# Seventh one-hot table lookup, on-chip zeroing of the first layer's padded weights, earlier weight splitting with finer waits, and a TensorE warm-up

A Trainium2 kernel in raw Bass, reviewed for correctness before it was run.

## The reference

~~~python
import numpy as np
import jax
import jax.numpy as jnp
def _softmax(x, axis=-1):
    return jax.nn.softmax(x, axis=axis)
def _gelu(x):
    return jax.nn.gelu(x, approximate=True)
def _silu(x):
    return jax.nn.silu(x)
def _sigmoid(x):
    return jax.nn.sigmoid(x)
def _layernorm(x, axis=-1, eps=1e-05):
    m = jnp.mean(x, axis=axis, keepdims=True)
    v = jnp.var(x, axis=axis, keepdims=True)
    return (x - m) / jnp.sqrt(v + eps)
def _scatter_add(tgt, idx, src, axis=0):
    return tgt.at[idx].add(src)
def _segment_sum(src, seg, n):
    return jax.ops.segment_sum(src, seg, n)
kernel_name = 'mk_dlrm_tower_d1_rec_r8_8940a3'
def setup_inputs(seed: int=0):
    np.random.seed(seed)
    _w = jnp.asarray
    def _rec_inputs():
        import jax
        import jax.numpy as jnp
        _tk = jax.random.key(seed)
        ids = jnp.stack([jax.random.randint(jax.random.fold_in(_tk, 200 + f), (512,), 0, v, jnp.int32) for f, v in enumerate([12500, 12500, 1250, 1250, 125000, 12500, 1000, 1250, 1000, 12500, 1250, 1000, 1250, 1000, 1000, 12500, 12500, 1000, 1000, 12500, 1000, 1250, 1250, 12500, 1250, 1000])], axis=1)
        tbl_0 = 0.05 * jax.random.normal(jax.random.fold_in(_tk, 500 + 0), (12500, 128), jnp.float32)
        tbl_1 = 0.05 * jax.random.normal(jax.random.fold_in(_tk, 500 + 1), (12500, 128), jnp.float32)
        tbl_2 = 0.05 * jax.random.normal(jax.random.fold_in(_tk, 500 + 2), (1250, 128), jnp.float32)
        tbl_3 = 0.05 * jax.random.normal(jax.random.fold_in(_tk, 500 + 3), (1250, 128), jnp.float32)
        tbl_4 = 0.05 * jax.random.normal(jax.random.fold_in(_tk, 500 + 4), (125000, 128), jnp.float32)
        tbl_5 = 0.05 * jax.random.normal(jax.random.fold_in(_tk, 500 + 5), (12500, 128), jnp.float32)
        tbl_6 = 0.05 * jax.random.normal(jax.random.fold_in(_tk, 500 + 6), (1000, 128), jnp.float32)
        tbl_7 = 0.05 * jax.random.normal(jax.random.fold_in(_tk, 500 + 7), (1250, 128), jnp.float32)
        tbl_8 = 0.05 * jax.random.normal(jax.random.fold_in(_tk, 500 + 8), (1000, 128), jnp.float32)
        tbl_9 = 0.05 * jax.random.normal(jax.random.fold_in(_tk, 500 + 9), (12500, 128), jnp.float32)
        tbl_10 = 0.05 * jax.random.normal(jax.random.fold_in(_tk, 500 + 10), (1250, 128), jnp.float32)
        tbl_11 = 0.05 * jax.random.normal(jax.random.fold_in(_tk, 500 + 11), (1000, 128), jnp.float32)
        tbl_12 = 0.05 * jax.random.normal(jax.random.fold_in(_tk, 500 + 12), (1250, 128), jnp.float32)
        tbl_13 = 0.05 * jax.random.normal(jax.random.fold_in(_tk, 500 + 13), (1000, 128), jnp.float32)
        tbl_14 = 0.05 * jax.random.normal(jax.random.fold_in(_tk, 500 + 14), (1000, 128), jnp.float32)
        tbl_15 = 0.05 * jax.random.normal(jax.random.fold_in(_tk, 500 + 15), (12500, 128), jnp.float32)
        tbl_16 = 0.05 * jax.random.normal(jax.random.fold_in(_tk, 500 + 16), (12500, 128), jnp.float32)
        tbl_17 = 0.05 * jax.random.normal(jax.random.fold_in(_tk, 500 + 17), (1000, 128), jnp.float32)
        tbl_18 = 0.05 * jax.random.normal(jax.random.fold_in(_tk, 500 + 18), (1000, 128), jnp.float32)
        tbl_19 = 0.05 * jax.random.normal(jax.random.fold_in(_tk, 500 + 19), (12500, 128), jnp.float32)
        tbl_20 = 0.05 * jax.random.normal(jax.random.fold_in(_tk, 500 + 20), (1000, 128), jnp.float32)
        tbl_21 = 0.05 * jax.random.normal(jax.random.fold_in(_tk, 500 + 21), (1250, 128), jnp.float32)
        tbl_22 = 0.05 * jax.random.normal(jax.random.fold_in(_tk, 500 + 22), (1250, 128), jnp.float32)
        tbl_23 = 0.05 * jax.random.normal(jax.random.fold_in(_tk, 500 + 23), (12500, 128), jnp.float32)
        tbl_24 = 0.05 * jax.random.normal(jax.random.fold_in(_tk, 500 + 24), (1250, 128), jnp.float32)
        tbl_25 = 0.05 * jax.random.normal(jax.random.fold_in(_tk, 500 + 25), (1000, 128), jnp.float32)
        _rk = jax.random.fold_in(_tk, 7)
        r_dense_features = -0.000520686 + 1.00062 * jax.random.normal(jax.random.fold_in(_rk, 101), (512, 128), jnp.float32)
        W_top1 = 0.0405887 * jax.random.normal(jax.random.fold_in(_tk, 801), (607, 512), jnp.float32)
        W_top2 = 0.0441942 * jax.random.normal(jax.random.fold_in(_tk, 802), (512, 256), jnp.float32)
        W_top3 = 0.0625 * jax.random.normal(jax.random.fold_in(_tk, 803), (256, 1), jnp.float32)
        b_top1 = jnp.zeros((512,), jnp.float32)
        b_top2 = jnp.zeros((256,), jnp.float32)
        return (r_dense_features, ids, tbl_0, tbl_1, tbl_2, tbl_3, tbl_4, tbl_5, tbl_6, tbl_7, tbl_8, tbl_9, tbl_10, tbl_11, tbl_12, tbl_13, tbl_14, tbl_15, tbl_16, tbl_17, tbl_18, tbl_19, tbl_20, tbl_21, tbl_22, tbl_23, tbl_24, tbl_25, W_top1, b_top1, W_top2, b_top2, W_top3)
    r_dense_features, ids, tbl_0, tbl_1, tbl_2, tbl_3, tbl_4, tbl_5, tbl_6, tbl_7, tbl_8, tbl_9, tbl_10, tbl_11, tbl_12, tbl_13, tbl_14, tbl_15, tbl_16, tbl_17, tbl_18, tbl_19, tbl_20, tbl_21, tbl_22, tbl_23, tbl_24, tbl_25, W_top1, b_top1, W_top2, b_top2, W_top3 = _rec_inputs()
    def _L0_rec_setup():
        import jax, jax.numpy as jnp
        import numpy as np
        NUM_SPARSE = 26
        EMBED_DIM = 128
        BATCH = 2048
        key = jax.random.key(seed)
        k1, k2 = jax.random.split(key)
        dense_features = jax.random.normal(k1, (BATCH, EMBED_DIM), dtype=jnp.float32)
        sparse_features = jax.random.normal(k2, (BATCH, NUM_SPARSE, EMBED_DIM), dtype=jnp.float32)
        return {'dense_features': dense_features, 'sparse_features': sparse_features}
    _L0_rec_all = _L0_rec_setup()
    _L0_rec_in = {k: v for k, v in _L0_rec_all.items() if k in ()}
    del _L0_rec_all
    return {'r_dense_features': r_dense_features, 'ids': ids, 'tbl_0': tbl_0, 'tbl_1': tbl_1, 'tbl_2': tbl_2, 'tbl_3': tbl_3, 'tbl_4': tbl_4, 'tbl_5': tbl_5, 'tbl_6': tbl_6, 'tbl_7': tbl_7, 'tbl_8': tbl_8, 'tbl_9': tbl_9, 'tbl_10': tbl_10, 'tbl_11': tbl_11, 'tbl_12': tbl_12, 'tbl_13': tbl_13, 'tbl_14': tbl_14, 'tbl_15': tbl_15, 'tbl_16': tbl_16, 'tbl_17': tbl_17, 'tbl_18': tbl_18, 'tbl_19': tbl_19, 'tbl_20': tbl_20, 'tbl_21': tbl_21, 'tbl_22': tbl_22, 'tbl_23': tbl_23, 'tbl_24': tbl_24, 'tbl_25': tbl_25, 'W_top1': W_top1, 'b_top1': b_top1, 'W_top2': W_top2, 'b_top2': b_top2, 'W_top3': W_top3}
def reference(r_dense_features, ids, tbl_0, tbl_1, tbl_2, tbl_3, tbl_4, tbl_5, tbl_6, tbl_7, tbl_8, tbl_9, tbl_10, tbl_11, tbl_12, tbl_13, tbl_14, tbl_15, tbl_16, tbl_17, tbl_18, tbl_19, tbl_20, tbl_21, tbl_22, tbl_23, tbl_24, tbl_25, W_top1, b_top1, W_top2, b_top2, W_top3):
    import jax
    import jax.numpy as jnp
    def _L0_rec_ref(dense_features, sparse_features):
        import jax, jax.numpy as jnp
        import numpy as np
        NUM_SPARSE = 26
        EMBED_DIM = 128
        BATCH = 2048
        F = NUM_SPARSE + 1
        combined = jnp.concatenate([dense_features[:, None, :], sparse_features], axis=1)
        interactions = jnp.einsum('bfd,bgd->bfg', combined, combined)
        iu, ju = jnp.triu_indices(F, k=1)
        interactions_flat = interactions[:, iu, ju]
        return jnp.concatenate([dense_features, interactions_flat], axis=1)
    e = jnp.stack([tbl_0[ids[:, 0]], tbl_1[ids[:, 1]], tbl_2[ids[:, 2]], tbl_3[ids[:, 3]], tbl_4[ids[:, 4]], tbl_5[ids[:, 5]], tbl_6[ids[:, 6]], tbl_7[ids[:, 7]], tbl_8[ids[:, 8]], tbl_9[ids[:, 9]], tbl_10[ids[:, 10]], tbl_11[ids[:, 11]], tbl_12[ids[:, 12]], tbl_13[ids[:, 13]], tbl_14[ids[:, 14]], tbl_15[ids[:, 15]], tbl_16[ids[:, 16]], tbl_17[ids[:, 17]], tbl_18[ids[:, 18]], tbl_19[ids[:, 19]], tbl_20[ids[:, 20]], tbl_21[ids[:, 21]], tbl_22[ids[:, 22]], tbl_23[ids[:, 23]], tbl_24[ids[:, 24]], tbl_25[ids[:, 25]]], axis=1)
    z = _L0_rec_ref(r_dense_features, e)
    z = z.reshape(z.shape[0], -1)
    h = jnp.concatenate([z, r_dense_features], axis=1)
    h = jnp.maximum(h @ W_top1 + b_top1, 0.0)
    h = jnp.maximum(h @ W_top2 + b_top2, 0.0)
    y = h @ W_top3
    return y
_drawn_inputs = setup_inputs
def setup_inputs(seed=0):
    import zlib
    import numpy as np
    out = dict(_drawn_inputs(seed))
    spreads = {'b_top1': (0.0, 0.1), 'b_top2': (0.0, 0.1)}
    factors = {}
    for name, (base, spread) in spreads.items():
        noise = np.random.default_rng([zlib.crc32(name.encode()), seed]).standard_normal(out[name].shape)
        drawn = base * np.exp(spread * noise) if base else spread * noise
        out[name] = jnp.asarray(drawn.astype(out[name].dtype))
    for name, factor in factors.items():
        out[name] = (out[name] * factor).astype(out[name].dtype)
    return out
~~~

## The kernel before

This version passed the check below.

~~~python
import concourse.bass as bass
from concourse import mybir
from concourse.alu_op_type import AluOpType
from contextlib import ExitStack
fp32 = mybir.dt.float32
fp32r = mybir.dt.float32r
i32 = mybir.dt.int32
ACT = mybir.ActivationFunctionType
BATCH, D, FIELDS = 512, 128, 26
NV = FIELDS + 1
TB = 128
TILES = BATCH // TB
N1, N2 = 512, 256
C1 = N1 // 128
QUADS, Q = 4, 32
SLOTS = NV - 1
ZC = -(-SLOTS // QUADS)
ZHALF = (ZC + 1) // 2
BIAS_ROW = Q * (SLOTS - QUADS * (ZC - 1))
GRP = 4
FOUR = Q * (QUADS - 1) + NV
VPAD = Q
SHARE = 125
PICKED = [13, 14, 17, 18, 20, 25]
NP = len(PICKED)
ACT_LOTS = [0] + [2] * (NP - 1)
BATCH_K = 8
GRAMS = TB // QUADS // BATCH_K
def runs(vectors):
    out = []
    for v in vectors:
        r = out[-1] if out else []
        if r and len(r) < GRP and (len(r) == 1 or v - r[-1] == r[1] - r[0]):
            r.append(v)
        else:
            out.append([v])
    return out
def span(run):
    return slice(run[0], run[-1] + 1, run[1] - run[0] if len(run) > 1 else 1)
GROUPS = runs([v for v in range(1, NV) if v - 1 not in PICKED])
NG = len(GROUPS)
EVEN, ODD = len(GROUPS[0::2]), len(GROUPS[1::2])
AFTER_PRODUCTS, IN_LAYER1, AFTER_LAYER1 = range(0, 2), range(2, 4), range(4, NG)
FIRST_TURNS = [[]] + [[m - 1] for m in range(1, NP - 2)] + [list(range(NP - 3, NG)), []]
WHOLE = [0] + [f + 1 for f in PICKED]
WHOLE_RUNS = runs(WHOLE)
GATHERED = sum(len(group) for group in GROUPS)
RING = 28
RING_OF = {v: n for n, v in enumerate(v for group in GROUPS for v in group)}
def place(t, v):
    return (t * GATHERED + RING_OF[v]) % RING
def last_turn(t, v):
    n = t * GATHERED + RING_OF[v] - RING
    if n < 0:
        return 0
    g = [g for g, group in enumerate(GROUPS) for _ in group][n % GATHERED]
    return n // GATHERED * NG + g + 1
def pair_row(i):
    return D + i * (NV - 1) - i * (i - 1) // 2
def chunk_rows(c):
    return BIAS_ROW + 1 if c == ZC - 1 else 128
W1_PIECES = [range(c, min(c + 2, ZC)) for c in range(0, ZC, 2)]
def slots_of(n):
    return range(QUADS * W1_PIECES[n][0], min(QUADS * (W1_PIECES[n][-1] + 1), SLOTS))
def dlrm_tower(nc, dense, ids, ids_by_field, tables, w1, b1, w2, b2, w3, out):
    LOTS = tables[PICKED[0]].shape[0] // SHARE
    DVE_LOTS = [LOTS - n for n in ACT_LOTS]
    for f in PICKED:
        assert LOTS * SHARE == tables[f].shape[0]
    with ExitStack() as ctx:
        def sb(name, shape, dt=fp32):
            return ctx.enter_context(nc.sbuf_tensor(name, shape, dt))
        def pb(name, shape):
            return ctx.enter_context(nc.psum_tensor(name, shape, fp32))
        def sem(name):
            return ctx.enter_context(nc.semaphore(name))
        idx = sb("idx", [TB, TILES, FIELDS], i32)
        idb = sb("idb", [128, 2, BATCH], i32)
        rowid = sb("rowid", [128, LOTS])
        minus_rowid = sb("minus_rowid", [128, LOTS])
        distance = sb("distance", [SHARE, max(ACT_LOTS), BATCH])
        raw = sb("raw", [SHARE, 2, LOTS, D])
        hi = sb("hi", [SHARE, 2, LOTS, D], fp32r)
        lo = sb("lo", [SHARE, 2, LOTS, D], fp32r)
        onehot = sb("onehot", [SHARE, 2, LOTS, BATCH], fp32r)
        whole = sb("whole", [D, 1 + NP, BATCH])
        drows = sb("drows", [TB, TILES, D])
        rows = sb("rows", [TB, RING, D])
        vecT = sb("vecT", [D, Q, QUADS, VPAD])
        dhi = sb("dhi", [D, TB], fp32r)
        dlo = sb("dlo", [D, TB], fp32r)
        pairs = sb("pairs", [128, ZC, TB])
        phi = sb("phi", [128, ZC, TB], fp32r)
        plo = sb("plo", [128, ZC, TB], fp32r)
        ident = sb("ident", [128, 128])
        zeros = sb("zeros", [128, N1])
        w1d = sb("w1d", [D, 2, N1])
        wdhi = sb("wdhi", [D, N1], fp32r)
        wdlo = sb("wdlo", [D, N1], fp32r)
        w1z = sb("w1z", [128, ZC, N1])
        wzhi = sb("wzhi", [128, ZC, N1], fp32r)
        wzlo = sb("wzlo", [128, ZC, N1], fp32r)
        w2s = sb("w2s", [128, C1, N2])
        b2s = sb("b2s", [128, N2])
        w3s = sb("w3s", [128, N2])
        h1 = sb("h1", [TB, C1, 128])
        h1T = sb("h1T", [128, C1, TB])
        h2 = sb("h2", [TB, N2])
        weighted = sb("weighted", [TB, N2])
        y = sb("y", [TB, TILES])
        turned = [pb(f"turned{k}", [128, GRP, TB]) for k in range(2)]
        gram = [pb(f"gram{k}", [128, BATCH_K, 128]) for k in range(2)]
        picked_acc = [gram[k][:, 0:GRP, :].rearrange("p a b -> p (a b)") for k in range(2)]
        h1p = pb("h1p", [TB, N1])
        h1Tp = pb("h1Tp", [128, C1, TB])
        h2p = h1Tp[:, 0:N2 // TB, :].rearrange("p a b -> p (a b)")
        ids_in = sem("ids_in")
        idb_in = [sem(f"idb_in{k}") for k in range(2)]
        table_in = [sem(f"table_in{k}") for k in range(2)]
        dense_in = sem("dense_in")
        zeros_ready = sem("zeros_ready")
        w1z_zero = [sem(f"w1z_zero{n}") for n in range(len(W1_PIECES))]
        w1z_in = [sem(f"w1z_in{n}") for n in range(len(W1_PIECES))]
        w1d_in = sem("w1d_in")
        small_in = sem("small_in")
        gathered = [[sem(f"gathered{k}_{g}") for g in range(NG)] for k in range(2)]
        ident_zero = sem("ident_zero")
        ident_ready = sem("ident_ready")
        rowid_ready = sem("rowid_ready")
        pads_zero = sem("pads_zero")
        w1d_added = sem("w1d_added")
        w1_hi = sem("w1_hi")
        w1_lo = sem("w1_lo")
        minus_ready = sem("minus_ready")
        distance_ready = sem("distance_ready")
        hi_ready = sem("hi_ready")
        lo_ready = sem("lo_ready")
        marked_dve = sem("marked_dve")
        marked_act = sem("marked_act")
        picked = sem("picked")
        dense_turned = sem("dense_turned")
        dense_kept = sem("dense_kept")
        kept = sem("kept")
        turn_done = sem("turn_done")
        vec_dve = sem("vec_dve")
        vec_act = sem("vec_act")
        spread = sem("spread")
        dhi_ready = sem("dhi_ready")
        dlo_ready = sem("dlo_ready")
        gram_done = sem("gram_done")
        pairs_dve = sem("pairs_dve")
        pairs_act = sem("pairs_act")
        phi_ready = sem("phi_ready")
        plo_ready = sem("plo_ready")
        h1_done = sem("h1_done")
        h1_ready = sem("h1_ready")
        h1T_done = sem("h1T_done")
        h1T_ready = sem("h1T_ready")
        h2_done = sem("h2_done")
        h2_ready = sem("h2_ready")
        y_ready = sem("y_ready")
        stored = sem("stored")
        block = ctx.enter_context(nc.Block())
        def parts(c):
            return slice(c[0], c[-1] + 1)
        @block.sync
        def _(sp):
            def load_table(m):
                f, k = PICKED[m], m % 2
                if m >= 2:
                    sp.wait_ge(lo_ready, m - 1)
                src = tables[f].rearrange("(p c) d -> p c d", c=LOTS)
                cut = SHARE - SHARE % 15
                for a, b in ((0, cut), (cut, SHARE)):
                    sp.dma_start(raw[a:b, k, :, :], src[a:b, :, :]).then_inc(table_in[k], 16)
            def load_ids(m):
                if m >= 2:
                    sp.wait_ge(marked_dve, sum(DVE_LOTS[:m - 1]))
                    if sum(ACT_LOTS[:m - 1]):
                        sp.wait_ge(marked_act, sum(ACT_LOTS[:m - 1]))
                f = PICKED[m]
                sp.dma_start(idb[:, m % 2, :],
                             ids_by_field[f:f + 1, :].to_broadcast([128, BATCH])).then_inc(idb_in[m % 2], 16)
            def clear_w1z(n):
                c = parts(W1_PIECES[n])
                sp.dma_start(w1z[:, c, :], zeros[:, :].unsqueeze(1).to_broadcast([128, c.stop - c.start, N1])
                             ).then_inc(w1z_zero[n], 16)
            def load_w1z(n):
                sp.wait_ge(w1z_zero[n], 16)
                for i in slots_of(n):
                    p = Q * (i % QUADS)
                    sp.dma_start(w1z[p + i + 1:p + NV, i // QUADS, :],
                                 w1[pair_row(i):pair_row(i) + NV - 1 - i, :]).then_inc(w1z_in[n], 16)
                if n == len(W1_PIECES) - 1:
                    sp.dma_start(w1z[BIAS_ROW:BIAS_ROW + 1, ZC - 1, :], b1).then_inc(w1z_in[n], 16)
            load_ids(0)
            sp.dma_start(idx[:, :, :], ids.rearrange("(t p) f -> p t f", p=TB)).then_inc(ids_in, 16)
            load_table(0)
            load_ids(1)
            load_table(1)
            sp.dma_start(drows[:, :, :], dense.rearrange("(t p) d -> p t d", p=TB)).then_inc(dense_in, 16)
            load_table(2)
            load_ids(2)
            sp.wait_ge(zeros_ready, 1)
            clear_w1z(0)
            clear_w1z(1)
            load_table(3)
            load_ids(3)
            sp.dma_start(w1d[:, 0, :], w1[0:D, :]).then_inc(w1d_in, 16)
            sp.dma_start(w1d[:, 1, :], w1[w1.shape[0] - D:, :]).then_inc(w1d_in, 16)
            clear_w1z(2)
            clear_w1z(3)
            for m in range(4, NP):
                load_table(m)
                load_ids(m)
                load_w1z(m - 4)
            for n in range(NP - 4, len(W1_PIECES)):
                load_w1z(n)
            sp.dma_start(w2s[:, :, :], w2.rearrange("(c p) n -> p c n", p=128)).then_inc(small_in, 16)
            sp.dma_start(b2s[:, :], b2.to_broadcast([128, N2])).then_inc(small_in, 16)
            sp.dma_start(w3s[:, :], w3.to_broadcast([128, N2])).then_inc(small_in, 16)
            sp.wait_ge(y_ready, TILES)
            sp.dma_start(out, y[:, :]).then_inc(stored, 16)
            sp.wait_ge(stored, 16)
        @block.gpsimd
        def _(pool):
            nc.gpsimd.iota(rowid[:, :], pattern=[[1, LOTS]], base=0, channel_multiplier=LOTS,
                           allow_small_or_imprecise_dtypes=True).then_inc(rowid_ready, 1)
            nc.gpsimd.memset(ident[:, :], 0.0).then_inc(ident_zero, 1)
            pool.wait_ge(ident_zero, 1)
            nc.gpsimd.affine_select(out=ident[:, :], in_=ident[:, :], compare_op=AluOpType.not_equal, fill=1.0,
                                    base=0, pattern=[[-1, 128]], channel_multiplier=1).then_inc(ident_ready, 1)
            nc.gpsimd.memset(zeros[:, :], 0.0).then_inc(zeros_ready, 1)
            pool.wait_ge(ids_in, 16)
            for t in range(TILES):
                for g, group in enumerate(GROUPS):
                    for v in group:
                        if last_turn(t, v):
                            pool.wait_ge(turn_done, last_turn(t, v))
                        pool.indirect_dma_start(rows[:, place(t, v), :], None, tables[v - 1][:, :],
                                                bass.IndirectOffsetOnAxis(ap=idx[:, t, v - 1:v], axis=0)
                                                ).then_inc(gathered[t % 2][g], 16)
        @block.tensor
        def _(pe):
            def pick(m):
                k = m % 2
                if m >= 2:
                    pe.wait_ge(kept, m - 1)
                pe.wait_ge(hi_ready, m + 1)
                for c in range(LOTS):
                    if c < DVE_LOTS[m]:
                        pe.wait_ge(marked_dve, sum(DVE_LOTS[:m]) + c + 1)
                    else:
                        pe.wait_ge(marked_act, sum(ACT_LOTS[:m]) + c - DVE_LOTS[m] + 1)
                    nc.tensor.matmul(picked_acc[k], hi[:, k, c, :], onehot[:, k, c, :], start=(c == 0), stop=False)
                pe.wait_ge(lo_ready, m + 1)
                for c in range(LOTS):
                    last = nc.tensor.matmul(picked_acc[k], lo[:, k, c, :], onehot[:, k, c, :],
                                            start=False, stop=(c == LOTS - 1))
                last.then_inc(picked, 1)
            def turn(t, g, free=True):
                group = GROUPS[g]
                pe.wait_ge(gathered[t % 2][g], (t // 2 + 1) * 16 * len(group))
                if free:
                    if g % 2 == 0:
                        pe.wait_ge(vec_dve, t * EVEN + g // 2)
                    else:
                        pe.wait_ge(vec_act, t * ODD + g // 2)
                for n, v in enumerate(group):
                    last = nc.tensor.transpose(turned[g % 2][:, n, :], rows[:, place(t, v), :], ident[:, :])
                last.then_inc(turn_done, 1)
            def products(t):
                pe.wait_ge(vec_dve, t * EVEN + EVEN)
                pe.wait_ge(vec_act, t * ODD + ODD)
                pe.wait_ge(spread, (t + 1) * len(WHOLE_RUNS))
                for n in range(GRAMS):
                    if n >= 2:
                        pe.wait_ge(pairs_dve, t * GRAMS + n - 1)
                        pe.wait_ge(pairs_act, t * GRAMS + n - 1)
                    for k in range(BATCH_K):
                        four = vecT[:, n * BATCH_K + k, :, :]
                        last = nc.tensor.matmul(gram[n % 2][0:FOUR, k, 0:QUADS * SLOTS],
                                                four.rearrange("p s v -> p (s v)")[:, 0:FOUR],
                                                four[:, :, 0:SLOTS], start=True, stop=True)
                    last.then_inc(gram_done, 1)
            def layer1(t, turns=()):
                pe.wait_ge(dhi_ready, t + 1)
                pe.wait_ge(dlo_ready, t + 1)
                nc.tensor.matmul(h1p[:, :], dhi[:, :], wdhi[:, :], start=True, stop=False)
                nc.tensor.matmul(h1p[:, :], dhi[:, :], wdlo[:, :], start=False, stop=False)
                nc.tensor.matmul(h1p[:, :], dlo[:, :], wdhi[:, :], start=False, stop=False)
                for half, chunks in enumerate((range(ZHALF), range(ZHALF, ZC))):
                    if half == 1:
                        for g in turns:
                            turn(t + 1, g)
                    pe.wait_ge(phi_ready, t * 2 + half + 1)
                    for c in chunks:
                        k = chunk_rows(c)
                        nc.tensor.matmul(h1p[:, :], phi[0:k, c, :], wzhi[0:k, c, :], start=False, stop=False)
                        nc.tensor.matmul(h1p[:, :], phi[0:k, c, :], wzlo[0:k, c, :], start=False, stop=False)
                    pe.wait_ge(plo_ready, t * 2 + half + 1)
                    for c in chunks:
                        k = chunk_rows(c)
                        last = nc.tensor.matmul(h1p[:, :], plo[0:k, c, :], wzhi[0:k, c, :],
                                                start=False, stop=(c == ZC - 1))
                last.then_inc(h1_done, 1)
            def turn_hidden(t):
                for n in range(C1):
                    if n % (C1 // 2) == 0:
                        pe.wait_ge(h1_ready, t * 2 + n // (C1 // 2) + 1)
                    if n == 0 and t > 0:
                        pe.wait_ge(h2_ready, t)
                    last = nc.tensor.transpose(h1Tp[:, n, :], h1[:, n, :], ident[:, :])
                last.then_inc(h1T_done, 1)
            def layer2(t):
                pe.wait_ge(h1T_ready, t + 1)
                for n in range(C1):
                    last = nc.tensor.matmul(h2p, h1T[:, n, :], w2s[:, n, :], start=(n == 0), stop=(n == C1 - 1))
                last.then_inc(h2_done, 1)
            pe.wait_ge(ident_ready, 1)
            for m in range(NP):
                pick(m)
                if m == 0:
                    pe.wait_ge(dense_in, 16)
                    for t in range(TILES):
                        last = nc.tensor.transpose(turned[1][:, t, :], drows[:, t, :], ident[:, :])
                    last.then_inc(dense_turned, 1)
                for g in FIRST_TURNS[m]:
                    if g == 1:
                        pe.wait_ge(dense_kept, 1)
                    turn(0, g, free=(g > 1))
            for t in range(TILES):
                more = t + 1 < TILES
                products(t)
                for g in AFTER_PRODUCTS if more else ():
                    turn(t + 1, g)
                if t == 0:
                    pe.wait_ge(w1_hi, 1 + len(W1_PIECES))
                    pe.wait_ge(w1_lo, 1 + len(W1_PIECES))
                    pe.wait_ge(small_in, 48)
                else:
                    layer2(t - 1)
                layer1(t, IN_LAYER1 if more else ())
                for g in AFTER_LAYER1 if more else ():
                    turn(t + 1, g)
                turn_hidden(t)
            layer2(TILES - 1)
        def pairs_copy(copy, s, n):
            for jm in range(QUADS):
                slots = len(range(jm, SLOTS, QUADS))
                a = s * SLOTS + jm
                last = copy(pairs[jm * Q:jm * Q + NV, 0:slots, s * Q + n * BATCH_K:s * Q + (n + 1) * BATCH_K],
                            gram[n % 2][s * Q:s * Q + NV, :, a:a + (slots - 1) * QUADS + 1:QUADS]
                            .rearrange("p k c -> p c k"))
            return last
        def vec_copy(copy, g):
            return copy(vecT[:, :, :, span(GROUPS[g])].rearrange("p k s v -> p v s k"),
                        turned[g % 2][:, 0:len(GROUPS[g]), :].rearrange("p v (s k) -> p v s k", k=Q))
        @block.vector
        def _(dve):
            def rest(out, whole_value, upper):
                return nc.vector.tensor_tensor(out, whole_value, upper.bitcast(fp32), AluOpType.subtract)
            def mark(m):
                k = m % 2
                dve.wait_ge(idb_in[k], 16 * (m // 2 + 1))
                if m >= 2:
                    dve.wait_ge(picked, m - 1)
                for c in range(DVE_LOTS[m]):
                    nc.vector.tensor_scalar(onehot[:, k, c, :], idb[0:SHARE, k, :], rowid[0:SHARE, c:c + 1],
                                            None, AluOpType.is_equal).then_inc(marked_dve, 1)
                dve.wait_ge(hi_ready, m + 1)
                rest(lo[:, k, :, :], raw[:, k, :, :], hi[:, k, :, :]).then_inc(lo_ready, 1)
            def w1_rest(n):
                c = parts(W1_PIECES[n])
                dve.wait_ge(w1_hi, n + 1)
                rest(wzlo[:, c, :], w1z[:, c, :], wzhi[:, c, :]).then_inc(w1_lo, 1)
                if n == len(W1_PIECES) - 1:
                    dve.wait_ge(w1_hi, n + 2)
                    rest(wdlo[:, :], w1d[:, 0, :], wdhi[:, :]).then_inc(w1_lo, 1)
            def group_copies(t, groups):
                for g in groups:
                    if g % 2 == 0:
                        dve.wait_ge(turn_done, t * NG + g + 1)
                        vec_copy(nc.vector.tensor_copy, g).then_inc(vec_dve, 1)
            def pair_copies(t):
                for n in range(GRAMS):
                    dve.wait_ge(gram_done, t * GRAMS + n + 1)
                    pairs_copy(nc.vector.tensor_copy, 0, n)
                    pairs_copy(nc.vector.tensor_copy, 1, n).then_inc(pairs_dve, 1)
                for half, c in enumerate((slice(0, ZHALF), slice(ZHALF, ZC))):
                    dve.wait_ge(phi_ready, t * 2 + half + 1)
                    rest(plo[:, c, :], pairs[:, c, :], phi[:, c, :]).then_inc(plo_ready, 1)
            def dense_rest(t):
                dve.wait_ge(dhi_ready, t + 1)
                rest(dlo[:, :], whole[:, 0, bass.ds(t * TB, TB)], dhi[:, :]).then_inc(dlo_ready, 1)
            def output(t):
                dve.wait_ge(h2_done, t + 1)
                nc.vector.tensor_tensor(h2[:, :], h2p, b2s[:, :], AluOpType.add).then_inc(h2_ready, 1)
                dve.wait_ge(h2_ready, t + 1)
                nc.vector.scalar_tensor_tensor(weighted[:, :], h2[:, :], 0.0, w3s[:, :], AluOpType.max, AluOpType.mult,
                                               accum_out=y[:, bass.ds(t, 1)]).then_inc(y_ready, 1)
            dve.wait_ge(rowid_ready, 1)
            mark(0)
            mark(1)
            nc.vector.memset(vecT[:, :, :, NV:VPAD], 0.0)
            nc.vector.memset(pairs[:, :, :], 0.0).then_inc(pads_zero, 1)
            dve.wait_ge(pads_zero, 1)
            nc.vector.memset(pairs[BIAS_ROW:BIAS_ROW + 1, ZC - 1, :], 1.0).then_inc(pads_zero, 1)
            for m in range(2, NP):
                mark(m)
                group_copies(0, FIRST_TURNS[m - 1])
            dve.wait_ge(w1d_in, 32)
            nc.vector.tensor_tensor(w1d[:, 0, :], w1d[:, 0, :], w1d[:, 1, :], AluOpType.add).then_inc(w1d_added, 1)
            for n in range(len(W1_PIECES)):
                w1_rest(n)
            dense_rest(0)
            pair_copies(0)
            with dve.Fori(0, TILES - 1) as t:
                group_copies(t + 1, range(NG))
                dense_rest(t + 1)
                pair_copies(t + 1)
                output(t)
            dve.wait_ge(y_ready, TILES - 1)
            output(TILES - 1)
        @block.scalar
        def _(act):
            def upper(m):
                k = m % 2
                act.wait_ge(table_in[k], 32 * (m // 2 + 1))
                if m >= 2:
                    act.wait_ge(picked, m - 1)
                nc.scalar.copy(hi[:, k, :, :], raw[:, k, :, :]).then_inc(hi_ready, 1)
                act.wait_ge(idb_in[k], 16 * (m // 2 + 1))
                mine, before = range(DVE_LOTS[m], LOTS), sum(ACT_LOTS[:m])
                if before:
                    act.wait_ge(marked_act, before)
                for n, c in enumerate(mine):
                    nc.scalar.activation(distance[:, n, :], idb[0:SHARE, k, :], ACT.Abs,
                                         bias=minus_rowid[0:SHARE, c:c + 1]).then_inc(distance_ready, 1)
                for n, c in enumerate(mine):
                    act.wait_ge(distance_ready, before + n + 1)
                    nc.scalar.activation(onehot[:, k, c, :], distance[:, n, :], ACT.Relu,
                                         bias=1.0, scale=-1.0).then_inc(marked_act, 1)
            def w1_upper(n):
                c = parts(W1_PIECES[n])
                act.wait_ge(w1z_in[n], 16 * (len(slots_of(n)) + (n == len(W1_PIECES) - 1)))
                nc.scalar.copy(wzhi[:, c, :], w1z[:, c, :]).then_inc(w1_hi, 1)
                if n == len(W1_PIECES) - 1:
                    act.wait_ge(w1d_added, 1)
                    nc.scalar.copy(wdhi[:, :], w1d[:, 0, :]).then_inc(w1_hi, 1)
            def keep(m):
                act.wait_ge(picked, m + 1)
                nc.scalar.copy(whole[:, 1 + m, :], picked_acc[m % 2]).then_inc(kept, 1)
            def spread_whole(t, which=range(len(WHOLE_RUNS))):
                for n in which:
                    run, at = WHOLE_RUNS[n], sum(len(r) for r in WHOLE_RUNS[:n])
                    nc.scalar.copy(vecT[:, :, :, span(run)].rearrange("p k s v -> p v s k"),
                                   whole[:, at:at + len(run), bass.ds(t * TB, TB)]
                                   .rearrange("p v (s k) -> p v s k", k=Q)).then_inc(spread, 1)
            def dense_upper(t):
                nc.scalar.copy(dhi[:, :], whole[:, 0, bass.ds(t * TB, TB)]).then_inc(dhi_ready, 1)
            def group_copies(t, groups):
                for g in groups:
                    if g % 2 == 1:
                        act.wait_ge(turn_done, t * NG + g + 1)
                        vec_copy(nc.scalar.copy, g).then_inc(vec_act, 1)
            def pair_copies(t):
                for n in range(GRAMS):
                    act.wait_ge(gram_done, t * GRAMS + n + 1)
                    pairs_copy(nc.scalar.copy, 2, n)
                    pairs_copy(nc.scalar.copy, 3, n).then_inc(pairs_act, 1)
                act.wait_ge(pairs_dve, t * GRAMS + GRAMS)
                act.wait_ge(pairs_act, t * GRAMS + GRAMS)
                for c in (slice(0, ZHALF), slice(ZHALF, ZC)):
                    nc.scalar.copy(phi[:, c, :], pairs[:, c, :]).then_inc(phi_ready, 1)
            def hidden(t):
                act.wait_ge(h1_done, t + 1)
                for half in range(2):
                    n = slice(half * C1 // 2, (half + 1) * C1 // 2)
                    nc.scalar.activation(h1[:, n, :], h1p[:, :].rearrange("b (n k) -> b n k", k=128)[:, n, :],
                                         ACT.Relu).then_inc(h1_ready, 1)
            def hidden_turned(t):
                act.wait_ge(h1T_done, t + 1)
                nc.scalar.copy(h1T[:, :, :], h1Tp[:, :, :]).then_inc(h1T_ready, 1)
            act.wait_ge(rowid_ready, 1)
            nc.scalar.mul(minus_rowid[:, :], rowid[:, :], -1.0).then_inc(minus_ready, 1)
            act.wait_ge(minus_ready, 1)
            upper(0)
            upper(1)
            for m in range(NP - 1):
                keep(m)
                if m == 0:
                    act.wait_ge(dense_turned, 1)
                    nc.scalar.copy(whole[:, 0, :], turned[1][:, :, :].rearrange("p a b -> p (a b)")
                                   ).then_inc(dense_kept, 1)
                group_copies(0, FIRST_TURNS[m])
                if m + 2 < NP:
                    upper(m + 2)
            w1_upper(0)
            w1_upper(1)
            act.wait_ge(kept, NP - 1)
            act.wait_ge(dense_kept, 1)
            act.wait_ge(pads_zero, 2)
            dense_upper(0)
            spread_whole(0, range(len(WHOLE_RUNS) - 1))
            keep(NP - 1)
            act.wait_ge(kept, NP)
            spread_whole(0, [len(WHOLE_RUNS) - 1])
            w1_upper(2)
            w1_upper(3)
            pair_copies(0)
            with act.Fori(0, TILES - 1) as t:
                spread_whole(t + 1)
                group_copies(t + 1, AFTER_PRODUCTS)
                group_copies(t + 1, IN_LAYER1)
                hidden(t)
                group_copies(t + 1, AFTER_LAYER1)
                hidden_turned(t)
                dense_upper(t + 1)
                pair_copies(t + 1)
            hidden(TILES - 1)
            hidden_turned(TILES - 1)
INPUTS = (["r_dense_features", "ids"] + [f"tbl_{f}" for f in range(FIELDS)]
          + ["W_top1", "b_top1", "W_top2", "b_top2", "W_top3"])
def kernel(**inputs):
    import numpy as np
    import concourse.bacc as bacc
    from concourse import mybir
    from concourse.bass_utils import run_bass_kernel_spmd as run
    nc = bacc.Bacc("TRN2", target_bir_lowering=False, num_devices=1)
    arrays, ap = {}, {}
    for name in INPUTS:
        a = np.asarray(inputs[name])
        if name in ("b_top1", "b_top2", "W_top3"):
            a = a.reshape(1, -1)
        a = np.ascontiguousarray(a)
        arrays["in_" + name] = a
        ap[name] = nc.dram_tensor("in_" + name, a.shape, mybir.dt.from_np(a.dtype), kind="ExternalInput").ap()
    arrays["in_ids_by_field"] = np.ascontiguousarray(arrays["in_ids"].T)
    ids_by_field = nc.dram_tensor("in_ids_by_field", (FIELDS, BATCH), mybir.dt.int32, kind="ExternalInput").ap()
    out = nc.dram_tensor("out_y", (TB, TILES), mybir.dt.float32, kind="ExternalOutput").ap()
    dlrm_tower(nc, ap["r_dense_features"], ap["ids"], ids_by_field, [ap[f"tbl_{f}"] for f in range(FIELDS)],
               ap["W_top1"], ap["b_top1"], ap["W_top2"], ap["b_top2"], ap["W_top3"], out)
    r = run(nc, [arrays], core_ids=[0])
    return r.results[0]["out_y"].T.reshape(BATCH, 1)
~~~

## The change

The change moves field 11, another 1000-row table, from the indirect gathers to the one-hot matmul path, leaving 19 gathered vectors per tile. The padded weight buffer `w1z` is now zeroed by a VectorE memset and a ScalarE copy, which replaces four broadcast DMAs and the `zeros` buffer. The dense part of `W_top1` is summed and split during the lookups, two weight remainders move between the first tile's pair copies, and TensorE waits for each half of the weights only where it uses them. A run of throwaway transposes at the start is meant to warm TensorE's clock.

~~~diff
--- before.py
+++ after.py
@@ -20,13 +20,16 @@
 GRP = 4
 FOUR = Q * (QUADS - 1) + NV
 VPAD = Q
 SHARE = 125
-PICKED = [13, 14, 17, 18, 20, 25]
+PICKED = [11, 13, 14, 17, 18, 20, 25]
 NP = len(PICKED)
 ACT_LOTS = [0] + [2] * (NP - 1)
 BATCH_K = 8
 GRAMS = TB // QUADS // BATCH_K
+W1D_AT = 4
+W1_BETWEEN = {1: 2, 2: 3}
+WARM_UP = 44
 def runs(vectors):
     out = []
     for v in vectors:
         r = out[-1] if out else []
@@ -92,9 +95,8 @@
         pairs = sb("pairs", [128, ZC, TB])
         phi = sb("phi", [128, ZC, TB], fp32r)
         plo = sb("plo", [128, ZC, TB], fp32r)
         ident = sb("ident", [128, 128])
-        zeros = sb("zeros", [128, N1])
         w1d = sb("w1d", [D, 2, N1])
         wdhi = sb("wdhi", [D, N1], fp32r)
         wdlo = sb("wdlo", [D, N1], fp32r)
         w1z = sb("w1z", [128, ZC, N1])
@@ -117,10 +119,10 @@
         ids_in = sem("ids_in")
         idb_in = [sem(f"idb_in{k}") for k in range(2)]
         table_in = [sem(f"table_in{k}") for k in range(2)]
         dense_in = sem("dense_in")
-        zeros_ready = sem("zeros_ready")
-        w1z_zero = [sem(f"w1z_zero{n}") for n in range(len(W1_PIECES))]
+        zeros_dve = sem("zeros_dve")
+        zeros_act = sem("zeros_act")
         w1z_in = [sem(f"w1z_in{n}") for n in range(len(W1_PIECES))]
         w1d_in = sem("w1d_in")
         small_in = sem("small_in")
         gathered = [[sem(f"gathered{k}_{g}") for g in range(NG)] for k in range(2)]
@@ -180,14 +182,11 @@
                         sp.wait_ge(marked_act, sum(ACT_LOTS[:m - 1]))
                 f = PICKED[m]
                 sp.dma_start(idb[:, m % 2, :],
                              ids_by_field[f:f + 1, :].to_broadcast([128, BATCH])).then_inc(idb_in[m % 2], 16)
-            def clear_w1z(n):
-                c = parts(W1_PIECES[n])
-                sp.dma_start(w1z[:, c, :], zeros[:, :].unsqueeze(1).to_broadcast([128, c.stop - c.start, N1])
-                             ).then_inc(w1z_zero[n], 16)
             def load_w1z(n):
-                sp.wait_ge(w1z_zero[n], 16)
+                sp.wait_ge(zeros_dve, 1)
+                sp.wait_ge(zeros_act, 1)
                 for i in slots_of(n):
                     p = Q * (i % QUADS)
                     sp.dma_start(w1z[p + i + 1:p + NV, i // QUADS, :],
                                  w1[pair_row(i):pair_row(i) + NV - 1 - i, :]).then_inc(w1z_in[n], 16)
@@ -200,17 +199,12 @@
             load_table(1)
             sp.dma_start(drows[:, :, :], dense.rearrange("(t p) d -> p t d", p=TB)).then_inc(dense_in, 16)
             load_table(2)
             load_ids(2)
-            sp.wait_ge(zeros_ready, 1)
-            clear_w1z(0)
-            clear_w1z(1)
             load_table(3)
             load_ids(3)
             sp.dma_start(w1d[:, 0, :], w1[0:D, :]).then_inc(w1d_in, 16)
             sp.dma_start(w1d[:, 1, :], w1[w1.shape[0] - D:, :]).then_inc(w1d_in, 16)
-            clear_w1z(2)
-            clear_w1z(3)
             for m in range(4, NP):
                 load_table(m)
                 load_ids(m)
                 load_w1z(m - 4)
@@ -229,9 +223,8 @@
             nc.gpsimd.memset(ident[:, :], 0.0).then_inc(ident_zero, 1)
             pool.wait_ge(ident_zero, 1)
             nc.gpsimd.affine_select(out=ident[:, :], in_=ident[:, :], compare_op=AluOpType.not_equal, fill=1.0,
                                     base=0, pattern=[[-1, 128]], channel_multiplier=1).then_inc(ident_ready, 1)
-            nc.gpsimd.memset(zeros[:, :], 0.0).then_inc(zeros_ready, 1)
             pool.wait_ge(ids_in, 16)
             for t in range(TILES):
                 for g, group in enumerate(GROUPS):
                     for v in group:
@@ -285,16 +278,22 @@
                     last.then_inc(gram_done, 1)
             def layer1(t, turns=()):
                 pe.wait_ge(dhi_ready, t + 1)
                 pe.wait_ge(dlo_ready, t + 1)
+                if t == 0:
+                    pe.wait_ge(w1_hi, 1)
+                    pe.wait_ge(w1_lo, 1)
                 nc.tensor.matmul(h1p[:, :], dhi[:, :], wdhi[:, :], start=True, stop=False)
                 nc.tensor.matmul(h1p[:, :], dhi[:, :], wdlo[:, :], start=False, stop=False)
                 nc.tensor.matmul(h1p[:, :], dlo[:, :], wdhi[:, :], start=False, stop=False)
                 for half, chunks in enumerate((range(ZHALF), range(ZHALF, ZC))):
                     if half == 1:
                         for g in turns:
                             turn(t + 1, g)
                     pe.wait_ge(phi_ready, t * 2 + half + 1)
+                    if t == 0:
+                        pe.wait_ge(w1_hi, 1 + len(W1_PIECES) * (half + 1) // 2)
+                        pe.wait_ge(w1_lo, 1 + len(W1_PIECES) * (half + 1) // 2)
                     for c in chunks:
                         k = chunk_rows(c)
                         nc.tensor.matmul(h1p[:, :], phi[0:k, c, :], wzhi[0:k, c, :], start=False, stop=False)
                         nc.tensor.matmul(h1p[:, :], phi[0:k, c, :], wzlo[0:k, c, :], start=False, stop=False)
@@ -313,12 +312,16 @@
                     last = nc.tensor.transpose(h1Tp[:, n, :], h1[:, n, :], ident[:, :])
                 last.then_inc(h1T_done, 1)
             def layer2(t):
                 pe.wait_ge(h1T_ready, t + 1)
+                if t == 0:
+                    pe.wait_ge(small_in, 48)
                 for n in range(C1):
                     last = nc.tensor.matmul(h2p, h1T[:, n, :], w2s[:, n, :], start=(n == 0), stop=(n == C1 - 1))
                 last.then_inc(h2_done, 1)
             pe.wait_ge(ident_ready, 1)
+            for n in range(WARM_UP):
+                nc.tensor.transpose(h1Tp[:, n % C1, :], ident[:, :], ident[:, :])
             for m in range(NP):
                 pick(m)
                 if m == 0:
                     pe.wait_ge(dense_in, 16)
@@ -333,13 +336,9 @@
                 more = t + 1 < TILES
                 products(t)
                 for g in AFTER_PRODUCTS if more else ():
                     turn(t + 1, g)
-                if t == 0:
-                    pe.wait_ge(w1_hi, 1 + len(W1_PIECES))
-                    pe.wait_ge(w1_lo, 1 + len(W1_PIECES))
-                    pe.wait_ge(small_in, 48)
-                else:
+                if t > 0:
                     layer2(t - 1)
                 layer1(t, IN_LAYER1 if more else ())
                 for g in AFTER_LAYER1 if more else ():
                     turn(t + 1, g)
@@ -364,30 +363,36 @@
                 k = m % 2
                 dve.wait_ge(idb_in[k], 16 * (m // 2 + 1))
                 if m >= 2:
                     dve.wait_ge(picked, m - 1)
+                if m == W1D_AT:
+                    dve.wait_ge(w1d_in, 32)
+                    nc.vector.tensor_tensor(w1d[:, 0, :], w1d[:, 0, :], w1d[:, 1, :], AluOpType.add
+                                            ).then_inc(w1d_added, 1)
                 for c in range(DVE_LOTS[m]):
                     nc.vector.tensor_scalar(onehot[:, k, c, :], idb[0:SHARE, k, :], rowid[0:SHARE, c:c + 1],
                                             None, AluOpType.is_equal).then_inc(marked_dve, 1)
                 dve.wait_ge(hi_ready, m + 1)
                 rest(lo[:, k, :, :], raw[:, k, :, :], hi[:, k, :, :]).then_inc(lo_ready, 1)
+            def w1d_rest():
+                dve.wait_ge(w1_hi, 1)
+                rest(wdlo[:, :], w1d[:, 0, :], wdhi[:, :]).then_inc(w1_lo, 1)
             def w1_rest(n):
                 c = parts(W1_PIECES[n])
-                dve.wait_ge(w1_hi, n + 1)
+                dve.wait_ge(w1_hi, n + 2)
                 rest(wzlo[:, c, :], w1z[:, c, :], wzhi[:, c, :]).then_inc(w1_lo, 1)
-                if n == len(W1_PIECES) - 1:
-                    dve.wait_ge(w1_hi, n + 2)
-                    rest(wdlo[:, :], w1d[:, 0, :], wdhi[:, :]).then_inc(w1_lo, 1)
             def group_copies(t, groups):
                 for g in groups:
                     if g % 2 == 0:
                         dve.wait_ge(turn_done, t * NG + g + 1)
                         vec_copy(nc.vector.tensor_copy, g).then_inc(vec_dve, 1)
-            def pair_copies(t):
+            def pair_copies(t, between={}):
                 for n in range(GRAMS):
                     dve.wait_ge(gram_done, t * GRAMS + n + 1)
                     pairs_copy(nc.vector.tensor_copy, 0, n)
                     pairs_copy(nc.vector.tensor_copy, 1, n).then_inc(pairs_dve, 1)
+                    if n in between:
+                        w1_rest(between[n])
                 for half, c in enumerate((slice(0, ZHALF), slice(ZHALF, ZC))):
                     dve.wait_ge(phi_ready, t * 2 + half + 1)
                     rest(plo[:, c, :], pairs[:, c, :], phi[:, c, :]).then_inc(plo_ready, 1)
             def dense_rest(t):
@@ -398,8 +403,9 @@
                 nc.vector.tensor_tensor(h2[:, :], h2p, b2s[:, :], AluOpType.add).then_inc(h2_ready, 1)
                 dve.wait_ge(h2_ready, t + 1)
                 nc.vector.scalar_tensor_tensor(weighted[:, :], h2[:, :], 0.0, w3s[:, :], AluOpType.max, AluOpType.mult,
                                                accum_out=y[:, bass.ds(t, 1)]).then_inc(y_ready, 1)
+            nc.vector.memset(w1z[:, 0:ZHALF, :], 0.0).then_inc(zeros_dve, 1)
             dve.wait_ge(rowid_ready, 1)
             mark(0)
             mark(1)
             nc.vector.memset(vecT[:, :, :, NV:VPAD], 0.0)
@@ -408,14 +414,13 @@
             nc.vector.memset(pairs[BIAS_ROW:BIAS_ROW + 1, ZC - 1, :], 1.0).then_inc(pads_zero, 1)
             for m in range(2, NP):
                 mark(m)
                 group_copies(0, FIRST_TURNS[m - 1])
-            dve.wait_ge(w1d_in, 32)
-            nc.vector.tensor_tensor(w1d[:, 0, :], w1d[:, 0, :], w1d[:, 1, :], AluOpType.add).then_inc(w1d_added, 1)
-            for n in range(len(W1_PIECES)):
-                w1_rest(n)
+            w1d_rest()
+            w1_rest(0)
+            w1_rest(1)
             dense_rest(0)
-            pair_copies(0)
+            pair_copies(0, W1_BETWEEN)
             with dve.Fori(0, TILES - 1) as t:
                 group_copies(t + 1, range(NG))
                 dense_rest(t + 1)
                 pair_copies(t + 1)
@@ -440,15 +445,15 @@
                 for n, c in enumerate(mine):
                     act.wait_ge(distance_ready, before + n + 1)
                     nc.scalar.activation(onehot[:, k, c, :], distance[:, n, :], ACT.Relu,
                                          bias=1.0, scale=-1.0).then_inc(marked_act, 1)
+            def w1d_upper():
+                act.wait_ge(w1d_added, 1)
+                nc.scalar.copy(wdhi[:, :], w1d[:, 0, :]).then_inc(w1_hi, 1)
             def w1_upper(n):
                 c = parts(W1_PIECES[n])
                 act.wait_ge(w1z_in[n], 16 * (len(slots_of(n)) + (n == len(W1_PIECES) - 1)))
                 nc.scalar.copy(wzhi[:, c, :], w1z[:, c, :]).then_inc(w1_hi, 1)
-                if n == len(W1_PIECES) - 1:
-                    act.wait_ge(w1d_added, 1)
-                    nc.scalar.copy(wdhi[:, :], w1d[:, 0, :]).then_inc(w1_hi, 1)
             def keep(m):
                 act.wait_ge(picked, m + 1)
                 nc.scalar.copy(whole[:, 1 + m, :], picked_acc[m % 2]).then_inc(kept, 1)
             def spread_whole(t, which=range(len(WHOLE_RUNS))):
@@ -483,8 +488,10 @@
                 act.wait_ge(h1T_done, t + 1)
                 nc.scalar.copy(h1T[:, :, :], h1Tp[:, :, :]).then_inc(h1T_ready, 1)
             act.wait_ge(rowid_ready, 1)
             nc.scalar.mul(minus_rowid[:, :], rowid[:, :], -1.0).then_inc(minus_ready, 1)
+            act.wait_ge(zeros_dve, 1)
+            nc.scalar.copy(w1z[:, ZHALF:ZC, :], w1z[:, 0:ZC - ZHALF, :]).then_inc(zeros_act, 1)
             act.wait_ge(minus_ready, 1)
             upper(0)
             upper(1)
             for m in range(NP - 1):
@@ -495,8 +502,10 @@
                                    ).then_inc(dense_kept, 1)
                 group_copies(0, FIRST_TURNS[m])
                 if m + 2 < NP:
                     upper(m + 2)
+                if m == W1D_AT:
+                    w1d_upper()
             w1_upper(0)
             w1_upper(1)
             act.wait_ge(kept, NP - 1)
             act.wait_ge(dense_kept, 1)
~~~

## The check

The check is the build for the chip, then a run in the instruction-level simulator with its race detector on. The run must end, and the outputs must be finite and agree with the reference within bounds. The ways it can end:

A. it passes
B. a data race: two accesses to the same memory (SBUF, PSUM or DRAM) that nothing orders, a PSUM bank conflict among them
C. a semaphore race: a wait that different increments can meet, or an increment or clear that is not ordered with a wait and can change what the wait sees
D. deadlock or hang: instructions wait on each other for ever, whether the build finds the cycle, the simulator stops, or the run times out
E. NaN or inf turns up in an output or on the way
F. wrong values: finite, but they differ from the reference by more than the check allows
G. a read of memory that was never written or still holds another tile's data, or an access out of bounds
H. the build refuses the kernel: no space, an operand or instruction that the hardware rules do not allow, or a check of the builder such as low-precision accumulation
I. the chip stops the program with an error

## The review, before the run

**Derived tables.** `PICKED` now has 7 fields, and `tbl_11` has 1000 rows, so `LOTS` stays 8.
- `GROUPS` is [1-4], [5-8], [9-11], [13,16], [17,20], [22-25]. `NG` is 6, `EVEN` and `ODD` are 3, and `GATHERED` is 19.
- `FIRST_TURNS` is [], [0], [1], [2], [3], [4,5], []. It has seven entries and covers every group once.
- `WHOLE_RUNS` is [0,12], [14,15], [18,19], [21,26]. The first three runs read `whole` slots 0–5, all covered by `kept >= NP - 1`. The last reads slots 6–7 after `act.wait_ge(kept, NP)`.

**Gather ring.** Gather N reuses the slot of N−28 and waits for that group's turn. Tile 2 maps to n = 10+r. Group 0 therefore waits for turn 3 or later, group 1 for turn 5 or later, and group 2 for turn 6 or later. Each new increment of `gathered[0][g]` follows the tile 0 wait on it. Tile 3 against tile 1 has the same offsets. A waited group ends at most at gather N−25, so there is no cycle.

**`w1z` zeroing.** DVE writes chunks 0–3 and increments `zeros_dve`. ACT waits on it, copies 0–2 into 4–6 and increments `zeros_act`. `load_w1z` waits on both, so the row DMAs follow both writes and ACT's read of chunks 0–2. The chain through `w1z_in` also orders ACT's later read of its own zeros. All seven chunks are covered. SP issues pieces 0, 1, 2 at m = 4, 5, 6 and piece 3 afterwards.

**`w1d`.** Both loads are issued after `load_ids(3)`, which needs only lots from tables 0 and 1. `mark(4)` can therefore meet `w1d_in >= 32` without a cycle. DVE's read back of its sum in `w1d_rest` is ordered through `w1d_added` and `w1_hi >= 1`.

**`w1_hi` and `w1_lo`.** Each has one incrementing engine. The order is the dense part, then pieces 0–3, giving values 1–5.
- `w1_rest(n)` waits for n+2, which matches.
- `layer1(0)` waits for 1, then 1+4·1//2 = 3 for chunks 0–3, then 5 for chunks 4–6.
- `w1_rest(2)` and `w1_rest(3)` sit inside `pair_copies(0)`. ACT issues `w1_upper(2)` and `w1_upper(3)` before its own `pair_copies(0)`, and they depend only on SP loads. `pairs_dve` is incremented before each inserted remainder, so TensorE's product waits are still met.

**`small_in`.** The wait moved to `layer2(0)`, the first use of `w2s`. DVE reads `b2s` and `w3s` after `h2_done`, which follows that wait.

**Lookup buffers.** The last lookup now uses k = 0, so `picked_acc[0]` shares a bank with `gram[0]`. `products(0)` waits for `spread >= 4`, and the last spread comes after `keep(6)`. Table 6 waits for `table_in[0] >= 128`, and its DMA follows `lo_ready >= 5`. `idb` reuse waits for `marked_dve >= 32` and `marked_act >= 8`.

**First turns.** `turn(0,4)` needs `vec_dve >= 2`, supplied after `mark(4)`. `turn(0,5)` needs `vec_act >= 2`, supplied at ACT's m = 4. Neither depends on a later pick.

**Space.** `whole` grows by 2 KiB per partition and `zeros` frees 2 KiB, so the total is unchanged at about 187 KiB. PSUM still uses eight banks.

**Numerics.** Field 11 uses the same hi/lo split and exact one-hot marks as the other picked fields. The padding zeros reach both `wzhi` and `wzlo`.

**Least trusted place.** The 44 warm-up transposes rewrite `h1Tp[:, n % C1, :]` with no semaphore between them, and `turn_hidden(0)` overwrites the result. `ident` is ordered by `ident_ready`, and nobody reads the bank before `turn_hidden(0)`. The Trainium skill's page on PSUM says matmuls start and complete in program order, so the writes land in issue order. The accumulating matmuls of the version that passed already rewrite one PSUM region on TensorE without waits.

Chances: A 92%, B 3%, C 1%, D 1.5%, E 0.5%, F 1%, G 0.5%, H 0.5%, I 0%.

Forecast: A

## The result

The version passed the check.

## Why

The pass fits the code at each risky place below. The slips described are readings of the code, not run.

**Warm-up transposes.** `nc.tensor.transpose(h1Tp[:, n % C1, :], ident[:, :], ident[:, :])` runs 44 times and rewrites four column blocks without semaphores. All the writers are on TensorE, and `pe.wait_ge(ident_ready, 1)` stands before them. The first reader of `h1Tp` is `hidden_turned(0)`, which waits for `h1T_done`. `turn_hidden(0)` raises that semaphore after overwriting all four blocks. Placed above the `ident_ready` wait, the loop would read `ident` while GpSimd writes it.

**Zeroing of `w1z`.** `ZHALF` is 4 and `ZC` is 7. The memset covers chunks 0–3, and the copy takes 0–2 into 4–6. ACT waits for `zeros_dve` before copying. `load_w1z` waits for both `zeros_dve` and `zeros_act`, so no weight row lands before the zeros or during ACT's read. Without the `zeros_act` wait, no semaphore would tie the row loads directly to the end of that copy.

**Counts of the weight splits.** The dense part now comes first on both counters, so the order is dense, then pieces 0–3.
- `w1_rest(n)` moved from `n + 1` to `n + 2`. Left at `n + 1`, it would accept the count before ACT had written that piece of `wzhi`.
- `layer1(0)` waits for 1, then 3, then 5. Chunks 0–3 are pieces 0 and 1, and chunks 4–6 are pieces 2 and 3, so each wait matches its chunks.

**The wait inside `mark(4)`.** In DVE's code, `dve.wait_ge(w1d_in, 32)` comes before the increment of `lo_ready` that makes it 5. In SP's code, the two `w1d` loads come before `for m in range(4, NP)`, and nothing ahead of them needs more than tables 0 and 1. Had those loads followed that loop, SP would stop in `load_table(6)` at `lo_ready >= 5`. DVE would stop in `mark(4)` at `w1d_in`, and neither could go on. With six picked tables the loop ended at `load_table(5)`, which needs only 4, so the seventh table makes this placement matter.

**Remainders among the pair copies.** `W1_BETWEEN` puts `w1_rest(2)` and `w1_rest(3)` after the `pairs_dve` increments of batches 1 and 2. ACT issues `w1_upper(2)` and `w1_upper(3)` before its own `pair_copies(0)`. Those wait only on SP's row loads, so the delay cannot close a circle through `products(0)`.

**The seventh lookup.** Pick 6 uses `picked_acc[0]`, the first of the two banks of `gram[0]`. `products(0)` waits for four `spread` increments, and the last is issued after `keep(NP - 1)` and `kept >= NP`. A slip that started products on the first three runs alone could overwrite the accumulator before or while ACT reads it.

The ring stays sound with 19 gathers per tile, since `last_turn` and `place` are both computed from `GATHERED`. `tbl_11` has 1000 rows, so the assertion `LOTS * SHARE == tables[f].shape[0]` holds. SBUF use is unchanged: `whole` grows by 2 KiB per partition, and `zeros` gave up 2 KiB.

The evidence is one pass of the whole version. It does not show which waits are redundant, how closely the outputs agree, or whether the change saves time.

## On a chip

A simulator pass does not show that the warm-up helps: the Trainium skill's page on TensorE says the full clock does not engage for transpose mode, and all 44 warm-up instructions are transposes. No chip run is shown, so the speed and the fp32r split's accuracy there remain open.

## The review in hindsight

The forecast was right. What decided it was recounting the derived tables for seven picked fields and then checking each moved wait against the new order of increments. The clearest case is `w1_hi` and `w1_lo` at 1 to 5, set against `n + 2` and against 1, 3 and 5 in `layer1(0)`.

The step on `w1d` was also decisive. It noted that the loads follow `load_ids(3)`, which needs only tables 0 and 1, so the wait inside `mark(4)` cannot close a cycle. It stopped short of saying how near the danger lies: `load_table(6)` needs the `lo_ready` increment that `mark(4)` makes after that wait.

The place named as least trusted, the unsynchronised warm-up writes, was closed with a stated ordering rule and a pattern already in the version that passed. No real flaw shows.

## What to carry to other kernels

When work that increments a shared counter is reordered, list the new order of increments and match every wait to it by number. When a wait moves earlier on one engine, walk the supplier's queue up to the increment and check that nothing ahead of it needs something the waiter produces later. When a constant list grows, recompute everything derived from it, such as turn schedules, buffer parity and ring distances, before reading the waits.
